# Value-operand buffers of windowed attention: one shared duplicated-high tile, a new zero-padded low tile, later production of both, and reordered second-block transposes

A Trainium2 kernel in raw Bass, reviewed for correctness before it was run.

## The reference

~~~python
import numpy as np
import jax
import jax.numpy as jnp
def _softmax(x, axis=-1):
    return jax.nn.softmax(x, axis=axis)
def _gelu(x):
    return jax.nn.gelu(x, approximate=True)
def _silu(x):
    return jax.nn.silu(x)
def _sigmoid(x):
    return jax.nn.sigmoid(x)
def _layernorm(x, axis=-1, eps=1e-05):
    m = jnp.mean(x, axis=axis, keepdims=True)
    v = jnp.var(x, axis=axis, keepdims=True)
    return (x - m) / jnp.sqrt(v + eps)
def _scatter_add(tgt, idx, src, axis=0):
    return tgt.at[idx].add(src)
def _segment_sum(src, seg, n):
    return jax.ops.segment_sum(src, seg, n)
kernel_name = 'mk_recurrent_d1_jaxref_r8_f4af7a'
def setup_inputs(seed: int=0):
    np.random.seed(seed)
    _w = jnp.asarray
    def _L0_attn_setup():
        import jax, jax.numpy as jnp
        import numpy as np
        HIDDEN = 512
        HEAD_DIM = 128
        N_Q_HEADS = 32
        N_KV_HEADS = 8
        SLIDING_WINDOW = 128
        ROPE_THETA = 10000.0
        BATCH, SEQ = (1, 256)
        def _rope(t, pos):
            d = t.shape[-1]
            half = d // 2
            inv_freq = ROPE_THETA ** (-jnp.arange(half, dtype=jnp.float32) / half)
            ang = pos[:, None].astype(jnp.float32) * inv_freq[None, :]
            cos = jnp.cos(ang)[None, :, None, :]
            sin = jnp.sin(ang)[None, :, None, :]
            t1, t2 = (t[..., :half], t[..., half:])
            return jnp.concatenate([t1 * cos - t2 * sin, t1 * sin + t2 * cos], axis=-1)
        key = jax.random.key(seed)
        ks = jax.random.split(key, 5)
        w_scale = HIDDEN ** (-0.5)
        return {'x': jax.random.normal(ks[0], (BATCH, SEQ, HIDDEN), jnp.float32), 'wq': jax.random.normal(ks[1], (HIDDEN, N_Q_HEADS * HEAD_DIM), jnp.float32) * w_scale, 'wk': jax.random.normal(ks[2], (HIDDEN, N_KV_HEADS * HEAD_DIM), jnp.float32) * w_scale, 'wv': jax.random.normal(ks[3], (HIDDEN, N_KV_HEADS * HEAD_DIM), jnp.float32) * w_scale, 'wo': jax.random.normal(ks[4], (N_Q_HEADS * HEAD_DIM, HIDDEN), jnp.float32) * w_scale}
    _L0_attn_in = _L0_attn_setup()
    def _L0_ffn_setup():
        import jax, jax.numpy as jnp
        import numpy as np
        GROUP = 64
        def dequant_q40(w, s, out_features, in_features):
            msb = w >> 4
            lsb = (w & 15 ^ 8) - 8
            g = jnp.concatenate([msb, lsb], axis=1).reshape(-1, GROUP)
            deq = g.astype(s.dtype) * s[:, None]
            return deq.reshape(out_features, in_features)
        key = jax.random.key(seed)
        ks = jax.random.split(key, 7)
        dim, hidden = (512, 1376)
        B, S = (2, 256)
        def packed(k, din, dout):
            return jax.random.randint(k, (din * dout // GROUP // 2, GROUP), -128, 128, dtype=jnp.int32)
        def scales(k, din, dout):
            return (jax.random.uniform(k, (din * dout // GROUP,), dtype=jnp.float32) + 0.5) * 0.01
        x = jax.random.normal(ks[0], (B, S, dim), dtype=jnp.float32)
        w1 = packed(ks[1], dim, hidden)
        s1 = scales(ks[2], dim, hidden)
        w2 = packed(ks[3], hidden, dim)
        s2 = scales(ks[4], hidden, dim)
        w3 = packed(ks[5], dim, hidden)
        s3 = scales(ks[6], dim, hidden)
        return {'x': x, 'w1': w1, 's1': s1, 'w2': w2, 's2': s2, 'w3': w3, 's3': s3}
    _L0_ffn_in = _L0_ffn_setup()
    _d = {'L0_attn_x': _L0_attn_in['x'], 'L0_attn_wq': _L0_attn_in['wq'], 'L0_attn_wk': _L0_attn_in['wk'], 'L0_attn_wv': _L0_attn_in['wv'], 'L0_attn_wo': _L0_attn_in['wo'], 'L0_ffn_w1': _L0_ffn_in['w1'], 'L0_ffn_s1': _L0_ffn_in['s1'], 'L0_ffn_w2': _L0_ffn_in['w2'], 'L0_ffn_s2': _L0_ffn_in['s2'], 'L0_ffn_w3': _L0_ffn_in['w3'], 'L0_ffn_s3': _L0_ffn_in['s3']}
    _x0 = _d['L0_attn_x']
    _d['L0_attn_x'] = jax.random.normal(jax.random.fold_in(jax.random.key(seed), 1), (4, 256, 512), dtype=_x0.dtype)
    del _x0
    return _d
def reference(L0_attn_x, L0_attn_wq, L0_attn_wk, L0_attn_wv, L0_attn_wo, L0_ffn_w1, L0_ffn_s1, L0_ffn_w2, L0_ffn_s2, L0_ffn_w3, L0_ffn_s3):
    def _L0_attn_ref(x, wq, wk, wv, wo):
        import jax, jax.numpy as jnp
        import numpy as np
        HIDDEN = 512
        HEAD_DIM = 128
        N_Q_HEADS = 32
        N_KV_HEADS = 8
        SLIDING_WINDOW = 128
        ROPE_THETA = 10000.0
        BATCH, SEQ = (1, 256)
        def _rope(t, pos):
            d = t.shape[-1]
            half = d // 2
            inv_freq = ROPE_THETA ** (-jnp.arange(half, dtype=jnp.float32) / half)
            ang = pos[:, None].astype(jnp.float32) * inv_freq[None, :]
            cos = jnp.cos(ang)[None, :, None, :]
            sin = jnp.sin(ang)[None, :, None, :]
            t1, t2 = (t[..., :half], t[..., half:])
            return jnp.concatenate([t1 * cos - t2 * sin, t1 * sin + t2 * cos], axis=-1)
        B, S, _ = x.shape
        G = N_Q_HEADS // N_KV_HEADS
        sm_scale = HEAD_DIM ** (-0.5)
        q = (x @ wq).reshape(B, S, N_Q_HEADS, HEAD_DIM)
        k = (x @ wk).reshape(B, S, N_KV_HEADS, HEAD_DIM)
        v = (x @ wv).reshape(B, S, N_KV_HEADS, HEAD_DIM)
        pos = jnp.arange(S)
        q = _rope(q, pos)
        k = _rope(k, pos)
        qg = q.reshape(B, S, N_KV_HEADS, G, HEAD_DIM)
        scores = jnp.einsum('bqhgd,bshd->bhgqs', qg, k) * sm_scale
        i = pos[:, None]
        j = pos[None, :]
        allowed = (j <= i) & (j > i - SLIDING_WINDOW)
        neg = jnp.finfo(scores.dtype).min
        scores = jnp.where(allowed[None, None, None], scores, neg)
        attn = jax.nn.softmax(scores, axis=-1)
        out = jnp.einsum('bhgqs,bshd->bqhgd', attn, v).reshape(B, S, N_Q_HEADS * HEAD_DIM)
        return out @ wo
    def _L0_ffn_ref(x, w1, s1, w2, s2, w3, s3):
        import jax, jax.numpy as jnp
        import numpy as np
        GROUP = 64
        def dequant_q40(w, s, out_features, in_features):
            msb = w >> 4
            lsb = (w & 15 ^ 8) - 8
            g = jnp.concatenate([msb, lsb], axis=1).reshape(-1, GROUP)
            deq = g.astype(s.dtype) * s[:, None]
            return deq.reshape(out_features, in_features)
        dim = x.shape[-1]
        hidden = w1.shape[0] * w1.shape[1] * 2 // dim
        W1 = dequant_q40(w1, s1, hidden, dim)
        W3 = dequant_q40(w3, s3, hidden, dim)
        W2 = dequant_q40(w2, s2, dim, hidden)
        a = jnp.einsum('bsd,hd->bsh', x, W1)
        b = jnp.einsum('bsd,hd->bsh', x, W3)
        h = jax.nn.silu(a) * b
        return jnp.einsum('bsh,dh->bsd', h, W2)
    x = L0_attn_x
    xn = _layernorm(x, axis=-1)
    s = _L0_attn_ref(xn, L0_attn_wq, L0_attn_wk, L0_attn_wv, L0_attn_wo)
    g = _silu(_L0_ffn_ref(xn, L0_ffn_w1, L0_ffn_s1, L0_ffn_w2, L0_ffn_s2, L0_ffn_w3, L0_ffn_s3))
    x = x + s * g
    return x
_drawn_inputs = setup_inputs
def setup_inputs(seed=0):
    import zlib
    import numpy as np
    out = dict(_drawn_inputs(seed))
    spreads = {}
    factors = {}
    for name, (base, spread) in spreads.items():
        noise = np.random.default_rng([zlib.crc32(name.encode()), seed]).standard_normal(out[name].shape)
        drawn = base * np.exp(spread * noise) if base else spread * noise
        out[name] = jnp.asarray(drawn.astype(out[name].dtype))
    for name, factor in factors.items():
        out[name] = (out[name] * factor).astype(out[name].dtype)
    return out
~~~

## The kernel before

This version passed the check below.

Parts that the change does not touch are left out, as marked.

~~~python
from contextlib import ExitStack
from functools import partial
import numpy as np
import concourse.bass as bass
from concourse import mybir
B, SEQ, D = 4, 256, 512
HD, NQ, NKV = 128, 32, 8
GH = NQ // NKV
HALF = HD // 2
F = 1376
GROUP = 64
P = 128
TOK = B * SEQ
NT = TOK // P
DT = D // P
IT = 512
FT = -(-F // P)
FR = F - (FT - 1) * P
PK = DT * P
FP = FT * P
EPS = 1e-5
SM = float(HD) ** -0.5
NEG = -3.0e38
TOP = 3.0e38
CHUNKS = 5 + GH
RING = CHUNKS
VH = NKV * HD // 2
VU = 4 * NT // 2
W2R = 6
LOWS = CHUNKS - 1
ALL_Y = NT * NKV
C_COS, C_SIN, C_MASK, C_ID, C_W = 0, SEQ, 2 * SEQ, 2 * SEQ + 5 * P, 2 * SEQ + 6 * P
def build(nc, x, wq, wk, wv, wo, w13, s13, w2, s2, const, shifts, out):
    f32, f32r, i32 = mybir.dt.float32, mybir.dt.float32r, mybir.dt.int32
    ALU, ACT = mybir.AluOpType, mybir.ActivationFunctionType
# ... lines 36 to 39 left out
    vals_v = nc.dram_tensor("vals", (TOK, NKV * HD), f32, kind="Internal").ap().rearrange("(t p) n -> p t n", p=P)
    ctx = ExitStack()
    with ctx:
        def sb(name, shape, dt, at=ctx):
            return at.enter_context(nc.sbuf_tensor(name, shape, dt))
        def sem(name):
            return ctx.enter_context(nc.semaphore(name))
# ... lines 47 to 89 left out
        kh = sb("kh", [P, 2, IT], f32r, main)
        kl = sb("kl", [P, 2, IT], f32r, main)
        q = sb("q", [P, GH, IT], f32, main)
        qh = sb("qh", [P, GH, 2, P], f32r, main)
        ql = sb("ql", [P, GH, 2, P], f32r, main)
        probs = sb("probs", [P, 2 * GH, 2 * P], f32, main)
        vraw = sb("vraw", [P, 2, IT // P, HD], f32, main)
        vh = sb("vh", [P, 2, IT // P, HD], f32r, main)
        vl = sb("vl", [P, 2, IT // P, HD], f32r, main)
        vtwice = sb("vtwice", [P, 2, IT // P, HD], f32r, main)
        pace = sb("pace", [P, 4 * GH], f32, main)
        nmx = sb("nmx", [P, 2 * GH, 2], f32, main)
        rsum = sb("rsum", [P, 2 * GH, 2], f32, main)
        rinv = sb("rinv", [P, 2 * GH, 2], f32, main)
        even_ph = sb("even_ph", [P, 64], f32, main)
        ph = sb("ph", [P, 3, GH * P], f32r, main)
        pl = sb("pl", [P, 3, GH * P], f32r, main)
        oh = sb("oh", [P, 4, GH, P], f32r, main)
        woh = sb("woh", [P, GH, D], f32r, main)
# ... lines 109 to 111 left out
        bank = [ctx.enter_context(nc.psum_tensor(f"bank{i}", [P, 512], f32)) for i in range(8)]
        S_B, PJ_B, T_B, O_B = bank[0:2], bank[2:4], bank[4:6], bank[6:8]
        X_B = (0, 1, 6, 7, 0, 1, 6, 7)
        F_B = (7, 6, 1, 0)
# ... lines 116 to 135 left out
        ab_ps, silu_done, h_done, hh_done, hl_done = (
            sem("ab_ps"), sem("silu_done"), sem("h_done"), sem("hh_done"), sem("hl_done"))
        ffn_ps, ffn_read, gate_done = sem("ffn_ps"), sem("ffn_read"), sem("gate_done")
        scores_ps, merged, masked, exp_done, rinv_done, probs_done = (
            sem("scores_ps"), sem("merged"), sem("masked"), sem("exp_done"), sem("rinv_done"), sem("probs_done"))
        probs_last = sem("probs_last")
        proj_ps, cos_done, swapped, sin_done, rope_done = (
            sem("proj_ps"), sem("cos_done"), sem("swapped"), sem("sin_done"), sem("rope_done"))
        khq_done, klq_done = sem("khq_done"), sem("klq_done")
        vh_done, vl_done, kept = sem("vh_done"), sem("vl_done"), sem("kept")
        early_hi, early_lo, kept_early = sem("early_hi"), sem("early_lo"), sem("kept_early")
        pT_ps, ph_done, pl_done = sem("pT_ps"), sem("ph_done"), sem("pl_done")
        o_ps, oh_done, ol_done = sem("o_ps"), sem("oh_done"), sem("ol_done")
        y_ps, acc_done = sem("y_ps"), sem("acc_done")
        wh_done, wl_done, wl_here = sem("wh_done"), sem("wl_done"), sem("wl_here")
        rest_mul, rest_done = sem("rest_mul"), sem("rest_done")
        final, last_final = sem("final"), sem("last_final")
        def wait(eng, s, value):
            if isinstance(value, int) and value <= 0:
# ... lines 155 to 158 left out
        PARTS = ((0,), (1,), (2, 3), (4, 5, 6, 7))
        LN_AT = (0, 4, 8, 14)
        FIRST_LOW = ((0, 0), (0, 1), (1, 0), (1, 1))
        THEN_LOW = ((0, 2), (0, 3), (1, 2), (1, 3))
        HERE = (0, 1, 2, 4, 6)
        THERE = (3, 5, 7)
# ... lines 165 to 182 left out
        def second(ap):
            return ap.rearrange("p (b t n) -> p b t n", b=2, t=2)[:, :, 1, :]
        def early_q(ap):
            return ap.rearrange("p (h t n) -> p h t n", h=GH, t=2)[:, :, 0, :]
        def late_q(ap):
# ... lines 188 to 200 left out
        def _(sp):
# ... lines 202 to 250 left out
            sp.dma_start(cst[:, 0:C_ID], const[:, 0:C_ID]).then_inc(const_in, 16)
            def load_in(slot, g, c):
                src = wk_v[:, :, bass.ds(g * HD, HD)] if c == 0 else \
                    wq_v[:, :, bass.ds(g * (GH * HD) + (c - 1) * HD, HD)]
                sp.dma_start(raw[:, slot, :].rearrange("p (t n) -> p t n", t=DT), src).then_inc(raw_in[slot], 16)
            def load_wo(slot, g, h):
                sp.dma_start(raw[:, slot, :], wo[bass.ds(g * (GH * HD) + h * HD, HD), :]).then_inc(raw_in[slot], 16)
            def load_v(g, bp):
                wait(sp, vl_done, cnt(1, g, bp, -1))
                sp.dma_start(vraw[:, bp, :, :], vals_v[:, bp * (IT // P):(bp + 1) * (IT // P), bass.ds(g * HD, HD)]) \
                    .then_inc(v_in[bp], 16)
            sp.wait_ge(wvl_first, 4)
            sp.wait_ge(wvl_done, 4)
            for t in range(3, FT):
                for m in range(2):
                    load13(t, m)
                load2(t - 2)
                if t == 3:
                    for c in range(5):
# ... lines 270 to 298 left out
            for t in range(NT):
                if t == 5:
                    sp.wait_ge(wl_here, NKV)
                else:
                    sp.wait_ge(wl_done, (in_low(NKV - 1, t) if t < 5 else wo_low(NKV - 1, t - 5)) + 1)
                sp.dma_start(raw[:, t, :], x_v[:, t, :]).then_inc(raw_in[t], 16)
            for t in range(NT - 1):
# ... lines 306 to 316 left out
        def _(pool):
            def w13_first(t, m):
                pool.wait_ge(W13h_done, 2 * t + m + 1)
                nc.gpsimd.tensor_tensor(W13l[:, t, m].rearrange("p t n -> p (t n)"), W13[:, m, :],
                                        W13h[:, t, m].rearrange("p t n -> p (t n)").bitcast(f32),
                                        ALU.subtract).then_inc(W13l_first, 1)
            def hid_lo(t, half):
                n = turn(t, half)
                pool.wait_ge(hh_done, n + 1)
                cols = slice(half * IT, half * IT + IT)
                nc.gpsimd.tensor_tensor(hl[:, t % 4, cols], act_h[:, n % 2, :], hh[:, t % 4, cols].bitcast(f32),
                                        ALU.subtract).then_inc(hl_done, 1)
            def w2_lo(t):
                pool.wait_ge(W2h_done, t + 1)
                nc.gpsimd.tensor_tensor(W2l[:, w2_slot(t), :], W2[:, t % 2, :], W2h[:, w2_slot(t), :].bitcast(f32),
                                        ALU.subtract).then_inc(W2l_done, 1)
            def wv_lo(half, d):
                s = DT * half + d
                pool.wait_ge(wvh_done, s + 1)
                nc.gpsimd.tensor_tensor(wvl[:, half, d, :], raw[:, s, :], wvh[:, half, d, :].bitcast(f32),
                                        ALU.subtract).then_inc(wvl_first, 1)
            nc.gpsimd.memset(idle[:, :], 0.0).then_inc(idle_set, 1)
            pool.wait_ge(xn_here, 1)
            wv_lo(0, 0)
            wv_lo(0, 1)
            pool.wait_ge(wvl_done, 2)
            wv_lo(1, 0)
            wv_lo(1, 1)
# ... lines 345 to 347 left out
            def w_lo(w, slot, hi, lo):
                pool.wait_ge(wh_done, w + 1)
                nc.gpsimd.tensor_tensor(lo, raw[:, slot, :], hi.bitcast(f32), ALU.subtract) \
                    .then_inc(wl_here if slot == 5 else wl_done, 1)
            def flat(ap):
                return ap.rearrange("p t n -> p (t n)")
# ... lines 354 to 364 left out
            def sin_part(g, bp, c):
                s = (5 * bp + c) % 2
                pool.wait_ge(swapped, cnt(5, g, bp, c + 1))
                v = swap[:, s, :].rearrange("p (b n) -> p b n", b=2)
                nc.gpsimd.tensor_tensor(v, v, spread(sin.unsqueeze(1), P, 2, SEQ), ALU.mult).then_inc(sin_done, 1)
                pool.wait_ge(sin_done, cnt(5, g, bp, c + 1))
                pool.wait_ge(cos_done, cnt(5, g, bp, c + 1))
                dst = q[:, c - 1, :] if c else k[:, bp, :]
                nc.gpsimd.tensor_tensor(dst, dst, swap[:, s, :], ALU.add).then_inc(rope_done, 1)
            pool.wait_ge(const_in, 16)
            sin_part(0, 0, 0)
            sin_part(0, 0, 1)
            for h in range(3):
                lo_wo(0, h)
            sin_part(0, 0, 2)
            lo_wo(0, 3)
            sin_part(0, 0, 3)
            sin_part(0, 0, 4)
            sin_part(0, 1, 0)
            def near(g, bp, b):
                late = spread(keep[:, HALF:P].unsqueeze(1), P, GH, HALF)
                early = spread(keep_twice[:, 0:HALF].unsqueeze(1), P, GH, HALF)
                pool.wait_ge(ph_done, cnt(4, g, bp, 2 * b + 2))
                wait(pool, o_ps, cnt(4, g, bp, 2 * b))
                nc.gpsimd.tensor_tensor(late_q(ph[:, 2, :]), late_q(ph[:, 1, :]).bitcast(f32), late,
                                        ALU.mult).then_inc(kept, 1)
                pool.wait_ge(pl_done, cnt(4, g, bp, 2 * b + 2))
                nc.gpsimd.tensor_tensor(late_q(pl[:, 2, :]), late_q(pl[:, 1, :]).bitcast(f32), late,
                                        ALU.mult).then_inc(kept, 1)
                pool.wait_ge(early_hi, cnt(2, g, bp, b + 1))
                pool.wait_ge(early_lo, cnt(2, g, bp, b + 1))
                nc.gpsimd.tensor_tensor(early_q(ph[:, 2, :]), early_q(ph[:, 2, :]).bitcast(f32), early,
                                        ALU.mult).then_inc(kept_early, 1)
            def rest_product(t):
                pool.wait_ge(acc_done, 8 * (NKV - 2) + t + 1)
                pool.wait_ge(gate_done, NT)
                nc.gpsimd.tensor_tensor(acc[:, t, :], acc[:, t, :], gate[:, t, :], ALU.mult).then_inc(rest_mul, 1)
            def rest_sum(t):
                pool.wait_ge(rest_mul, t + 1)
                pool.wait_ge(raw_in[t], raw_use(t, NKV))
                nc.gpsimd.tensor_tensor(acc[:, t, :], acc[:, t, :], raw[:, t, :], ALU.add) \
                    .then_inc(rest_done, 1)
            def add_rest(t):
                pool.wait_ge(acc_done, 8 * (NKV - 1) + t + 1)
                nc.gpsimd.tensor_tensor(gate[:, t, :], gate[:, t, :], acc[:, t, :], ALU.add).then_inc(final, 1)
            def step(g, bp, last):
                ng, nbp = (g, 1) if bp == 0 else (g + 1, 0)
# ... lines 412 to 462 left out
        def _(act):
# ... lines 464 to 577 left out
            def halves(g, bp, c):
                a = 5 * bp + c
                act.wait_ge(proj_ps, cnt(5, g, bp, c + 1))
                wait(act, rope_done, cnt(5, g, bp, c - 1))
                src = PJ_B[a % 2]
                nc.scalar.activation(swap[0:HALF, a % 2, :], src[HALF:P, :], ACT.Copy)
                nc.scalar.activation(swap[HALF:P, a % 2, :], src[0:HALF, :], ACT.Copy).then_inc(swapped, 1)
            def kq_hi(g, bp, c):
                act.wait_ge(rope_done, cnt(5, g, bp, c + 1))
                if c:
                    nc.scalar.activation(qh[:, c - 1], second(q[:, c - 1]), ACT.Copy).then_inc(khq_done, 1)
                else:
                    wait(act, scores_ps, cnt(8, g, bp, -8))
                    nc.scalar.activation(kh[:, bp, :], k[:, bp, :], ACT.Copy).then_inc(khq_done, 1)
            def v_hi(g, bp):
                act.wait_ge(v_in[bp], 16 * (g + 1))
                wait(act, o_ps, cnt(4, g, bp, -4))
                nc.scalar.activation(vh[:, bp, :, :], vraw[:, bp, :, :], ACT.Copy)
                first_rows = vraw[0:HALF, bp, :, :]
                nc.scalar.activation(vtwice[0:HALF, bp, :, :], first_rows, ACT.Copy)
                nc.scalar.activation(vtwice[HALF:P, bp, :, :], first_rows, ACT.Copy).then_inc(vh_done, 1)
            def exps(g, bp, b, h):
                s = 4 * b + h
                act.wait_ge(masked, cnt(8, g, bp, s + 1))
                for i, (c0, c1) in enumerate(((0, P), (P, 2 * P))):
                    e = nc.scalar.activation(probs[:, s, c0:c1], probs[:, s, c0:c1], ACT.Exp,
                                             bias=nmx[:, s, i:i + 1], scale=-1.0, accum_out=rsum[:, s, i:i + 1])
                e.then_inc(exp_done, 1)
            def weigh(g, bp, b, h):
                s = 4 * b + h
# ... lines 608 to 611 left out
                m.then_inc(probs_done, 1)
            def p_hi(g, bp, b, r):
                act.wait_ge(pT_ps, cnt(4, g, bp, 2 * b + r + 1))
                wait(act, o_ps, cnt(4, g, bp, 2 * b))
                nc.scalar.activation(ph[:, r, :], T_B[r][:, :], ACT.Copy).then_inc(ph_done, 1)
                if r == 1:
                    act.wait_ge(ph_done, cnt(4, g, bp, 2 * b + 2))
                    nc.scalar.activation(early_q(ph[0:HALF, 2, :]), early_q(ph[0:HALF, 1, :]).bitcast(f32),
                                         ACT.Copy).then_inc(early_hi, 1)
            def o_hi(g, bp, j):
                act.wait_ge(o_ps, cnt(4, g, bp, j + 1))
                wait(act, y_ps, cnt(4, g, bp, j - 3))
                nc.scalar.activation(oh[:, j].rearrange("p h n -> p (h n)"), O_B[j % 2][:, :],
                                     ACT.Copy).then_inc(oh_done, 1)
            def gates(tiles):
                for t in tiles:
# ... lines 628 to 634 left out
            act.wait_ge(ffn_ps, 5 * NT)
            for h in range(3):
                hi_wo(0, h)
            halves(0, 0, 2)
            v_hi(0, 0)
            gates(range(4))
            hi_wo(0, 3)
            halves(0, 0, 3)
            kq_hi(0, 0, 2)
            halves(0, 0, 4)
            kq_hi(0, 0, 3)
            gates((7, 6, 4))
            kq_hi(0, 0, 4)
            exps(0, 0, 0, 0)
            exps(0, 0, 0, 1)
            exps(0, 0, 0, 2)
            exps(0, 0, 0, 3)
            halves(0, 1, 0)
            def first_step():
# ... lines 654 to 667 left out
                kq_hi(0, 1, 2)
                p_hi(0, 0, 1, 0)
                p_hi(0, 0, 1, 1)
                halves(0, 1, 4)
                kq_hi(0, 1, 3)
                o_hi(0, 0, 2)
                o_hi(0, 0, 3)
                exps(0, 1, 0, 0)
                kq_hi(0, 1, 4)
                for h in range(1, GH):
                    exps(0, 1, 0, h)
                for c in range(5):
                    hi_in(1, c)
                gates((5,))
            def step(g, bp, last):
                ng, nbp = (g, 1) if bp == 0 else (g + 1, 0)
                more = not (last and bp == 1)
                w = bp == 0
                nxt = w and not last
                if not more:
# ... lines 688 to 712 left out
                o_hi(g, bp, 0)
                o_hi(g, bp, 1)
                kq_hi(ng, nbp, 0)
                halves(ng, nbp, 2)
                exps(g, bp, 1, 2)
                exps(g, bp, 1, 3)
                halves(ng, nbp, 3)
                kq_hi(ng, nbp, 1)
                p_hi(g, bp, 1, 0)
                if last:
                    p_hi(g, bp, 1, 1)
                    kq_hi(ng, nbp, 2)
                else:
                    kq_hi(ng, nbp, 2)
                    p_hi(g, bp, 1, 1)
                halves(ng, nbp, 4)
                kq_hi(ng, nbp, 3)
                o_hi(g, bp, 2)
                o_hi(g, bp, 3)
                exps(ng, nbp, 0, 0)
                kq_hi(ng, nbp, 4)
                exps(ng, nbp, 0, 1)
                if last:
                    weigh(ng, nbp, 0, 0)
                    weigh(ng, nbp, 0, 1)
                exps(ng, nbp, 0, 2)
                exps(ng, nbp, 0, 3)
                if last:
                    weigh(ng, nbp, 0, 2)
                    weigh(ng, nbp, 0, 3)
                    exps(ng, nbp, 1, 0)
                    exps(ng, nbp, 1, 1)
                if nxt:
                    for c in range(5):
                        hi_in(g + 1, c)
# ... lines 748 to 756 left out
        def _(dve):
# ... lines 758 to 791 left out
            def norm_here(i):
                dve.wait_ge(ln_small, LN_AT[part_of(i)] + 5)
                nc.vector.tensor_scalar(xn[:, i, :], xn[:, i, :], mv[:, i, 0:1], std[:, 3, i:i + 1],
                                        ALU.subtract, ALU.mult).then_inc(xn_here, 1)
            def two_norms(i):
                dve.wait_ge(ln_small, LN_AT[i] + 4)
                for half, done in enumerate((xn_first, xn_here)):
                    cols = slice(half * D // 2, (half + 1) * D // 2)
                    nc.vector.tensor_scalar(xn[:, i, cols], xn[:, i, cols], mv[:, i, 0:1], std[:, 3, i:i + 1],
                                            ALU.subtract, ALU.mult).then_inc(done, 1)
            def first_x_lo(half):
                ready, done = ((xh_first, xl_first), (xh_done, xl_done))[half]
                dve.wait_ge(ready, 1)
                nc.vector.tensor_tensor(xl[:, 2 * half:2 * half + 2, 0:P],
                                        bank[half][:, half * D // 2:(half + 1) * D // 2].rearrange("p (t n) -> p t n", t=2),
                                        xh[:, 2 * half:2 * half + 2, 0:P].bitcast(f32),
                                        ALU.subtract).then_inc(done, 1)
            def x_lo(i):
                dve.wait_ge(xh_done, i + 1)
                cols = slice(i * P, (i + 1) * P)
                nc.vector.tensor_tensor(xl[:, :, cols], bank[X_B[i]][:, :].rearrange("p (t n) -> p t n", t=DT),
                                        xh[:, :, cols].bitcast(f32), ALU.subtract).then_inc(xl_done, 1)
            def nib13(t, m):
                s = t % 2
# ... lines 816 to 939 left out
            def cos_part(g, bp, c):
# ... lines 941 to 944 left out
                nc.vector.tensor_tensor(dst.rearrange("p (b n) -> p b n", b=2),
                                        PJ_B[(5 * bp + c) % 2][:, :].rearrange("p (b n) -> p b n", b=2),
                                        spread(cos.unsqueeze(1), P, 2, SEQ), ALU.mult).then_inc(cos_done, 1)
            def kq_lo(g, bp, c):
                dve.wait_ge(khq_done, cnt(5, g, bp, c + 1))
                if c:
                    nc.vector.tensor_tensor(ql[:, c - 1], second(q[:, c - 1]), qh[:, c - 1].bitcast(f32),
                                            ALU.subtract).then_inc(klq_done, 1)
                else:
                    nc.vector.tensor_tensor(kl[:, bp, :], k[:, bp, :], kh[:, bp, :].bitcast(f32),
                                            ALU.subtract).then_inc(klq_done, 1)
            def masking(g, bp, b, h0, heads=2):
                wait(dve, pT_ps, cnt(4, g, bp, 2 * b - 2))
# ... lines 958 to 974 left out
            def both(g, bp, b, h0, done=probs_done):
# ... lines 976 to 981 left out
                nc.vector.tensor_tensor(v, v, spread(w, P, 4, P), ALU.mult).then_inc(done, 2)
            def p_lo(g, bp, b, r):
                dve.wait_ge(ph_done, cnt(4, g, bp, 2 * b + r + 1))
                if r == 0:
                    nc.vector.tensor_tensor(late_q(pl[:, 0, :]), late_q(T_B[0][:, :]),
                                            late_q(ph[:, 0, :]).bitcast(f32), ALU.subtract)
                    nc.vector.tensor_tensor(early_q(ph[HALF:P, 0, :]), early_q(T_B[0][0:HALF, :]),
                                            early_q(ph[0:HALF, 0, :]).bitcast(f32), ALU.subtract).then_inc(pl_done, 1)
                    return
                nc.vector.tensor_tensor(pl[:, r, :], T_B[r][:, :], ph[:, r, :].bitcast(f32),
                                        ALU.subtract).then_inc(pl_done, 1)
                nc.vector.tensor_tensor(early_q(ph[HALF:P, 2, :]), early_q(T_B[1][0:HALF, :]),
                                        early_q(ph[0:HALF, 1, :]).bitcast(f32), ALU.subtract).then_inc(early_lo, 1)
            def v_lo(g, bp):
                dve.wait_ge(vh_done, cnt(1, g, bp, 1))
                nc.vector.tensor_tensor(vl[:, bp, :, :], vraw[:, bp, :, :], vh[:, bp, :, :].bitcast(f32),
                                        ALU.subtract).then_inc(vl_done, 1)
            def first_wo_lo(g):
                dve.wait_ge(wh_done, wo_chunk(g, 0) + 1)
                nc.vector.tensor_tensor(wol[:, 0, :], raw[:, 5, :], woh[:, 0, :].bitcast(f32),
                                        ALU.subtract).then_inc(wl_here, 1)
            def o_lo(g, bp, j):
                dve.wait_ge(oh_done, cnt(4, g, bp, j + 1))
                nc.vector.tensor_tensor(ol[:, j].rearrange("p h n -> p (h n)"), O_B[j % 2][:, :],
                                        oh[:, j].rearrange("p h n -> p (h n)").bitcast(f32),
                                        ALU.subtract).then_inc(ol_done, 1)
            def accumulate(g, bp, t):
                dve.wait_ge(y_ps, cnt(4, g, bp, t + 1))
# ... lines 1010 to 1037 left out
            cos_part(0, 0, 0)
            ffn_add(FT // 2 - 1, range(4, 6))
            cos_part(0, 0, 1)
            ffn_add(FT // 2 - 1, range(6, NT))
            kq_lo(0, 0, 0)
            kq_lo(0, 0, 1)
            cos_part(0, 0, 2)
            ffn_add(FT // 2, range(4))
            v_lo(0, 0)
            cos_part(0, 0, 3)
            kq_lo(0, 0, 2)
            ffn_add(FT // 2, (7, 6))
            cos_part(0, 0, 4)
            ffn_add(FT // 2, (4,))
            kq_lo(0, 0, 3)
            masking(0, 0, 0, 0)
            kq_lo(0, 0, 4)
            masking(0, 0, 0, 2)
            both(0, 0, 0, 0)
            def first_step():
# ... lines 1058 to 1080 left out
                cos_part(0, 1, 4)
                o_lo(0, 0, 2)
                o_lo(0, 0, 3)
                kq_lo(0, 1, 3)
                masking(0, 1, 0, 1, 1)
                kq_lo(0, 1, 4)
                accumulate(0, 0, 1)
                masking(0, 1, 0, 2)
                both(0, 1, 0, 0)
                accumulate(0, 0, 2)
                both(0, 1, 0, 2)
                accumulate(0, 0, 3)
            def step(g, bp, last):
                ng, nbp = (g, 1) if bp == 0 else (g + 1, 0)
                more = not (last and bp == 1)
                if not more:
                    p_lo(g, bp, 0, 0)
                    p_lo(g, bp, 0, 1)
                    both(g, bp, 1, 2, probs_last)
# ... lines 1100 to 1124 left out
                masking(g, bp, 1, 2)
                both(g, bp, 1, 2)
                cos_part(ng, nbp, 3)
                kq_lo(ng, nbp, 1)
                if last:
                    finish(0, 0)
                else:
                    accumulate(g, bp, 0)
                p_lo(g, bp, 1, 0)
                if last:
                    p_lo(g, bp, 1, 1)
                    kq_lo(ng, nbp, 2)
                else:
                    kq_lo(ng, nbp, 2)
                    p_lo(g, bp, 1, 1)
                masking(ng, nbp, 0, 0, 1)
                cos_part(ng, nbp, 4)
                o_lo(g, bp, 2)
                o_lo(g, bp, 3)
                kq_lo(ng, nbp, 3)
                masking(ng, nbp, 0, 1, 1)
                kq_lo(ng, nbp, 4)
                if last:
                    inverse(ng, nbp, 0, 0)
                    inverse(ng, nbp, 0, 1)
                    finish(0, 1)
                    masking(ng, nbp, 0, 2)
                    inverse(ng, nbp, 0, 2)
                    inverse(ng, nbp, 0, 3)
                    masking(ng, nbp, 1, 0)
                    finish(0, 2)
                    masking(ng, nbp, 1, 2)
                    inverse(ng, nbp, 1, 0)
                    inverse(ng, nbp, 1, 1)
                    return
                accumulate(g, bp, 1)
                masking(ng, nbp, 0, 2)
                both(ng, nbp, 0, 0)
                accumulate(g, bp, 2)
                both(ng, nbp, 0, 2)
                accumulate(g, bp, 3)
            def group(g, last=False):
                step(g, 0, last)
                step(g, 1, last)
            first_step()
            step(0, 1, False)
            with dve.Fori(1, NKV - 1) as g:
                group(g)
            group(NKV - 1, True)
        @block.tensor
        def _(pe):
# ... lines 1176 to 1224 left out
            def v_cross(n, d):
                i, half = unit(n)
                return nc.tensor.matmul(bank[2 + n % 4][:, :], xl[:, d, i * P:(i + 1) * P], wvh[:, half, d, :],
                                        start=False, stop=False)
            def v_low(n, d):
                i, half = unit(n)
                return nc.tensor.matmul(bank[2 + n % 4][:, :], xh[:, d, i * P:(i + 1) * P], wvl[:, half, d, :],
# ... lines 1232 to 1280 left out
            def v_unit(n, ahead=None):
# ... lines 1282 to 1289 left out
                three(bank[2 + n % 4][:, :], [(xh[:, d, cols], xl[:, d, cols], wvh[:, half, d, :], wvl[:, half, d, :])
                                              for d in range(DT)], {1: ahead} if ahead else None).then_inc(vu_ps, 1)
            def keep_busy(n):
                for _ in range(n):
# ... lines 1294 to 1329 left out
            w2_mult(FT // 2 - 1, (0, 1), range(4))
            def project(g, bp, c, ahead=None):
                if bp == 0:
                    pe.wait_ge(wl_done, in_low(g, c) + 1)
# ... lines 1334 to 1338 left out
            def scores(g, bp, b, h):
                s = 4 * b + h
                if b == 0:
                    pe.wait_ge(rope_done, cnt(5, g, bp, h + 2))
                wait(pe, masked, cnt(8, g, bp, s - 1))
                c = b * SEQ
# ... lines 1345 to 1347 left out
                three(S_B[s % 2][:, P:3 * P], [(qh[:, h, b, :], ql[:, h, b, :], kh[:, bp, c:c + SEQ],
                                                kl[:, bp, c:c + SEQ])]).then_inc(scores_ps, 1)
            def p_turn(g, bp, b, r, end=False):
                if r == 0:
                    pe.wait_ge(probs_done, cnt(8, g, bp, 4 * b + 2))
# ... lines 1353 to 1357 left out
                        if end:
                            pe.wait_ge(probs_last, 2)
                        else:
                            pe.wait_ge(probs_done, cnt(8, g, bp, 4 * b + 4))
                    i = nc.tensor.transpose(T_B[r][:, h * P:(h + 1) * P],
                                            probs[:, 4 * b + h, r * P:(r + 1) * P], ident)
                i.then_inc(pT_ps, 1)
            def attend(g, bp, b, end=False):
                pe.wait_ge(vl_done, cnt(1, g, bp, 1))
                for t in range(2):
                    j = 2 * b + t
                    if b == 1:
                        pe.wait_ge(ol_done, cnt(4, g, bp, t + 1))
                    if b == 0 and t == 0:
                        wait(pe, acc_done, cnt(4, g, bp, -1 if end else 0))
                    elif b == 1 and t == 1 and not end:
                        pe.wait_ge(acc_done, cnt(4, g, bp, 1))
                    pe.wait_ge(pl_done, cnt(4, g, bp, 2 * b + t + 1))
                    near_h, near_l, both_h, both_l = [v[:, bp, 2 * b, :] for v in (vh, vl)] + [p_[:, t, :] for p_ in (ph, pl)]
                    if t == 0:
                        o_early, o_late = early_q(O_B[j % 2][:, :]), late_q(O_B[j % 2][:, :])
                        nc.tensor.matmul(o_early, vtwice[:, bp, 2 * b, :], early_q(both_h), start=True, stop=False)
                        nc.tensor.matmul(o_early, vl[0:HALF, bp, 2 * b, :], early_q(ph[0:HALF, 0, :]),
                                         start=False, stop=True)
                        nc.tensor.matmul(o_late, near_h, late_q(both_h), start=True, stop=False)
                        nc.tensor.matmul(o_late, near_h, late_q(both_l), start=False, stop=False)
                        nc.tensor.matmul(o_late, near_l, late_q(both_h), start=False, stop=True).then_inc(o_ps, 1)
                        continue
                    nc.tensor.matmul(O_B[j % 2][:, :], near_h, both_h, start=True, stop=False)
                    nc.tensor.matmul(O_B[j % 2][:, :], near_h, both_l, start=False, stop=False)
                    nc.tensor.matmul(O_B[j % 2][:, :], near_l, both_h, start=False, stop=False)
                    step_h, step_l = [v[:, bp, 2 * b + 1, :] for v in (vh, vl)]
                    pe.wait_ge(kept, cnt(4, g, bp, 2 * b + 1))
                    o_early, o_late = early_q(O_B[j % 2][:, :]), late_q(O_B[j % 2][:, :])
                    nc.tensor.matmul(o_late, step_h, late_q(ph[:, 2, :]), start=False, stop=False)
                    nc.tensor.matmul(o_late, step_l, late_q(ph[:, 2, :]), start=False, stop=False)
                    pe.wait_ge(kept, cnt(4, g, bp, 2 * b + 2))
                    nc.tensor.matmul(o_late, step_h, late_q(pl[:, 2, :]), start=False, stop=False)
                    pe.wait_ge(kept_early, cnt(2, g, bp, b + 1))
                    nc.tensor.matmul(o_early, vtwice[:, bp, 2 * b + 1, :], early_q(ph[:, 2, :]), start=False, stop=False)
                    nc.tensor.matmul(o_early, vl[0:HALF, bp, 2 * b + 1, :], early_q(ph[0:HALF, 2, :]),
                                     start=False, stop=True).then_inc(o_ps, 1)
            def out_project(g, bp, t, ahead=None):
                pe.wait_ge(ol_done, cnt(4, g, bp, min(t + 2, 4)))
                if t >= 2:
                    pe.wait_ge(acc_done, cnt(4, g, bp, t - 1))
                if bp == 0 and t == 0:
                    pe.wait_ge(wl_here, g + 1)
                    pe.wait_ge(wl_done, wo_low(g, GH - 1) + 1)
                three(y_bank(g, bp, t)[:, :], [(oh[:, t, h, :], ol[:, t, h, :], woh[:, h, :], wol[:, h, :])
# ... lines 1408 to 1439 left out
            def first_step():
                def turned():
                    p_turn(0, 0, 0, 0)
                    p_turn(0, 0, 0, 1)
                scores(0, 0, 1, 0)
                scores(0, 0, 1, 1)
                project(0, 1, 1, {3: turned})
                project(0, 1, 2)
                pe.wait_ge(ffn_read, 6 * NT)
                attend(0, 0, 0)
                scores(0, 0, 1, 2)
                scores(0, 0, 1, 3)
                project(0, 1, 3)
                out_project(0, 0, 0)
                project(0, 1, 4, {1: lambda: p_turn(0, 0, 1, 0), 2: lambda: p_turn(0, 0, 1, 1)})
                scores(0, 1, 0, 0)
                attend(0, 0, 1)
                scores(0, 1, 0, 1)
                out_project(0, 0, 1)
# ... lines 1459 to 1462 left out
            def step(g, bp, last):
# ... lines 1464 to 1478 left out
                scores(g, bp, 1, 0)
                scores(g, bp, 1, 1)
                project(ng, nbp, 1)
                attend(g, bp, 0)
                project(ng, nbp, 2)
                scores(g, bp, 1, 2)
                scores(g, bp, 1, 3)
                project(ng, nbp, 3)
                out_project(g, bp, 0)
                project(ng, nbp, 4, {1: lambda: p_turn(g, bp, 1, 0), 2: lambda: p_turn(g, bp, 1, 1)})
                scores(ng, nbp, 0, 0)
                attend(g, bp, 1)
                scores(ng, nbp, 0, 1)
                out_project(g, bp, 1)
                scores(ng, nbp, 0, 2)
                scores(ng, nbp, 0, 3)
                if last:
                    def first_two():
                        scores(ng, nbp, 1, 0)
# ... lines 1498 to 1544 left out
def kernel(**inputs):
# ... lines 1546 to 1554 left out
    for name, a in [(n, own["L0_attn_" + n]) for n in ("x", "wq", "wk", "wv", "wo")] + [
# ... lines 1556 to 1559 left out
        args.append(nc.dram_tensor(f"in_{name}", a.shape, _mybir.dt.from_np(a.dtype), kind="ExternalInput").ap())
    args.append(nc.dram_tensor("out_0", (B, SEQ, D), _mybir.dt.float32, kind="ExternalOutput").ap())
# ... lines 1562 to 1565 left out
~~~

## The change

The early-query products in `attend` should contract over all 128 partitions, so the 64-row operand `vl[0:HALF]` gives way to `vlow`, which holds the low parts of V in its first 64 rows and zeros below. `vtwice` drops to one buffer, which pays for `vlow`. Both are filled by the new helpers `v_twice` and `v_low` late in the preceding step, once the previous attention has finished, and this shortens `v_hi`. The second block's two transposes are also issued together, with `p_hi` and `p_lo` consuming them ahead of the third key/query split.

~~~diff
--- before.py
+++ after.py
@@ -95,9 +95,10 @@
         probs = sb("probs", [P, 2 * GH, 2 * P], f32, main)
         vraw = sb("vraw", [P, 2, IT // P, HD], f32, main)
         vh = sb("vh", [P, 2, IT // P, HD], f32r, main)
         vl = sb("vl", [P, 2, IT // P, HD], f32r, main)
-        vtwice = sb("vtwice", [P, 2, IT // P, HD], f32r, main)
+        vtwice = sb("vtwice", [P, IT // P, HD], f32r, main)
+        vlow = sb("vlow", [P, IT // P, HD], f32r, main)
         pace = sb("pace", [P, 4 * GH], f32, main)
         nmx = sb("nmx", [P, 2 * GH, 2], f32, main)
         rsum = sb("rsum", [P, 2 * GH, 2], f32, main)
         rinv = sb("rinv", [P, 2 * GH, 2], f32, main)
@@ -141,8 +142,9 @@
         probs_last = sem("probs_last")
         proj_ps, cos_done, swapped, sin_done, rope_done = (
             sem("proj_ps"), sem("cos_done"), sem("swapped"), sem("sin_done"), sem("rope_done"))
         khq_done, klq_done = sem("khq_done"), sem("klq_done")
+        twice_done, low_done, low_rows = sem("twice_done"), sem("low_done"), sem("low_rows")
         vh_done, vl_done, kept = sem("vh_done"), sem("vl_done"), sem("kept")
         early_hi, early_lo, kept_early = sem("early_hi"), sem("early_lo"), sem("kept_early")
         pT_ps, ph_done, pl_done = sem("pT_ps"), sem("ph_done"), sem("pl_done")
         o_ps, oh_done, ol_done = sem("o_ps"), sem("oh_done"), sem("ol_done")
@@ -256,8 +258,10 @@
             def load_wo(slot, g, h):
                 sp.dma_start(raw[:, slot, :], wo[bass.ds(g * (GH * HD) + h * HD, HD), :]).then_inc(raw_in[slot], 16)
             def load_v(g, bp):
                 wait(sp, vl_done, cnt(1, g, bp, -1))
+                wait(sp, twice_done, cnt(1, g, bp, -1))
+                wait(sp, low_done, cnt(1, g, bp, -1))
                 sp.dma_start(vraw[:, bp, :, :], vals_v[:, bp * (IT // P):(bp + 1) * (IT // P), bass.ds(g * HD, HD)]) \
                     .then_inc(v_in[bp], 16)
             sp.wait_ge(wvl_first, 4)
             sp.wait_ge(wvl_done, 4)
@@ -379,8 +383,11 @@
             sin_part(0, 0, 2)
             lo_wo(0, 3)
             sin_part(0, 0, 3)
             sin_part(0, 0, 4)
+            pool.wait_ge(rope_done, 5)
+            nc.gpsimd.memset(vlow[HALF:P, :, :].bitcast(f32), 0.0).then_inc(low_rows, 1)
+            pool.wait_ge(low_rows, 1)
             sin_part(0, 1, 0)
             def near(g, bp, b):
                 late = spread(keep[:, HALF:P].unsqueeze(1), P, GH, HALF)
                 early = spread(keep_twice[:, 0:HALF].unsqueeze(1), P, GH, HALF)
@@ -591,12 +598,13 @@
                     nc.scalar.activation(kh[:, bp, :], k[:, bp, :], ACT.Copy).then_inc(khq_done, 1)
             def v_hi(g, bp):
                 act.wait_ge(v_in[bp], 16 * (g + 1))
                 wait(act, o_ps, cnt(4, g, bp, -4))
-                nc.scalar.activation(vh[:, bp, :, :], vraw[:, bp, :, :], ACT.Copy)
-                first_rows = vraw[0:HALF, bp, :, :]
-                nc.scalar.activation(vtwice[0:HALF, bp, :, :], first_rows, ACT.Copy)
-                nc.scalar.activation(vtwice[HALF:P, bp, :, :], first_rows, ACT.Copy).then_inc(vh_done, 1)
+                nc.scalar.activation(vh[:, bp, :, :], vraw[:, bp, :, :], ACT.Copy).then_inc(vh_done, 1)
+            def v_twice(g, bp):
+                wait(act, o_ps, cnt(4, g, bp, 0))
+                nc.scalar.activation(vtwice[0:HALF, :, :], vraw[0:HALF, bp, :, :], ACT.Copy)
+                nc.scalar.activation(vtwice[HALF:P, :, :], vraw[0:HALF, bp, :, :], ACT.Copy).then_inc(twice_done, 1)
             def exps(g, bp, b, h):
                 s = 4 * b + h
                 act.wait_ge(masked, cnt(8, g, bp, s + 1))
                 for i, (c0, c1) in enumerate(((0, P), (P, 2 * P))):
@@ -640,8 +648,9 @@
             gates(range(4))
             hi_wo(0, 3)
             halves(0, 0, 3)
             kq_hi(0, 0, 2)
+            v_twice(0, 0)
             halves(0, 0, 4)
             kq_hi(0, 0, 3)
             gates((7, 6, 4))
             kq_hi(0, 0, 4)
@@ -673,10 +682,12 @@
                 o_hi(0, 0, 2)
                 o_hi(0, 0, 3)
                 exps(0, 1, 0, 0)
                 kq_hi(0, 1, 4)
-                for h in range(1, GH):
-                    exps(0, 1, 0, h)
+                exps(0, 1, 0, 1)
+                v_twice(0, 1)
+                exps(0, 1, 0, 2)
+                exps(0, 1, 0, 3)
                 for c in range(5):
                     hi_in(1, c)
                 gates((5,))
             def step(g, bp, last):
@@ -718,14 +729,10 @@
                 exps(g, bp, 1, 3)
                 halves(ng, nbp, 3)
                 kq_hi(ng, nbp, 1)
                 p_hi(g, bp, 1, 0)
-                if last:
-                    p_hi(g, bp, 1, 1)
-                    kq_hi(ng, nbp, 2)
-                else:
-                    kq_hi(ng, nbp, 2)
-                    p_hi(g, bp, 1, 1)
+                p_hi(g, bp, 1, 1)
+                kq_hi(ng, nbp, 2)
                 halves(ng, nbp, 4)
                 kq_hi(ng, nbp, 3)
                 o_hi(g, bp, 2)
                 o_hi(g, bp, 3)
@@ -734,8 +741,9 @@
                 exps(ng, nbp, 0, 1)
                 if last:
                     weigh(ng, nbp, 0, 0)
                     weigh(ng, nbp, 0, 1)
+                v_twice(ng, nbp)
                 exps(ng, nbp, 0, 2)
                 exps(ng, nbp, 0, 3)
                 if last:
                     weigh(ng, nbp, 0, 2)
@@ -995,8 +1003,13 @@
             def v_lo(g, bp):
                 dve.wait_ge(vh_done, cnt(1, g, bp, 1))
                 nc.vector.tensor_tensor(vl[:, bp, :, :], vraw[:, bp, :, :], vh[:, bp, :, :].bitcast(f32),
                                         ALU.subtract).then_inc(vl_done, 1)
+            def v_low(g, bp):
+                dve.wait_ge(vh_done, cnt(1, g, bp, 1))
+                wait(dve, o_ps, cnt(4, g, bp, 0))
+                nc.vector.tensor_tensor(vlow[0:HALF, :, :], vraw[0:HALF, bp, :, :], vh[0:HALF, bp, :, :].bitcast(f32),
+                                        ALU.subtract).then_inc(low_done, 1)
             def first_wo_lo(g):
                 dve.wait_ge(wh_done, wo_chunk(g, 0) + 1)
                 nc.vector.tensor_tensor(wol[:, 0, :], raw[:, 5, :], woh[:, 0, :].bitcast(f32),
                                         ALU.subtract).then_inc(wl_here, 1)
@@ -1043,8 +1056,9 @@
             kq_lo(0, 0, 1)
             cos_part(0, 0, 2)
             ffn_add(FT // 2, range(4))
             v_lo(0, 0)
+            v_low(0, 0)
             cos_part(0, 0, 3)
             kq_lo(0, 0, 2)
             ffn_add(FT // 2, (7, 6))
             cos_part(0, 0, 4)
@@ -1086,8 +1100,9 @@
                 kq_lo(0, 1, 4)
                 accumulate(0, 0, 1)
                 masking(0, 1, 0, 2)
                 both(0, 1, 0, 0)
+                v_low(0, 1)
                 accumulate(0, 0, 2)
                 both(0, 1, 0, 2)
                 accumulate(0, 0, 3)
             def step(g, bp, last):
@@ -1130,14 +1145,10 @@
                     finish(0, 0)
                 else:
                     accumulate(g, bp, 0)
                 p_lo(g, bp, 1, 0)
-                if last:
-                    p_lo(g, bp, 1, 1)
-                    kq_lo(ng, nbp, 2)
-                else:
-                    kq_lo(ng, nbp, 2)
-                    p_lo(g, bp, 1, 1)
+                p_lo(g, bp, 1, 1)
+                kq_lo(ng, nbp, 2)
                 masking(ng, nbp, 0, 0, 1)
                 cos_part(ng, nbp, 4)
                 o_lo(g, bp, 2)
                 o_lo(g, bp, 3)
@@ -1147,8 +1158,9 @@
                 if last:
                     inverse(ng, nbp, 0, 0)
                     inverse(ng, nbp, 0, 1)
                     finish(0, 1)
+                    v_low(ng, nbp)
                     masking(ng, nbp, 0, 2)
                     inverse(ng, nbp, 0, 2)
                     inverse(ng, nbp, 0, 3)
                     masking(ng, nbp, 1, 0)
@@ -1159,8 +1171,9 @@
                     return
                 accumulate(g, bp, 1)
                 masking(ng, nbp, 0, 2)
                 both(ng, nbp, 0, 0)
+                v_low(ng, nbp)
                 accumulate(g, bp, 2)
                 both(ng, nbp, 0, 2)
                 accumulate(g, bp, 3)
             def group(g, last=False):
@@ -1363,8 +1376,11 @@
                                             probs[:, 4 * b + h, r * P:(r + 1) * P], ident)
                 i.then_inc(pT_ps, 1)
             def attend(g, bp, b, end=False):
                 pe.wait_ge(vl_done, cnt(1, g, bp, 1))
+                if b == 0:
+                    pe.wait_ge(twice_done, cnt(1, g, bp, 1))
+                    pe.wait_ge(low_done, cnt(1, g, bp, 1))
                 for t in range(2):
                     j = 2 * b + t
                     if b == 1:
                         pe.wait_ge(ol_done, cnt(4, g, bp, t + 1))
@@ -1375,10 +1391,10 @@
                     pe.wait_ge(pl_done, cnt(4, g, bp, 2 * b + t + 1))
                     near_h, near_l, both_h, both_l = [v[:, bp, 2 * b, :] for v in (vh, vl)] + [p_[:, t, :] for p_ in (ph, pl)]
                     if t == 0:
                         o_early, o_late = early_q(O_B[j % 2][:, :]), late_q(O_B[j % 2][:, :])
-                        nc.tensor.matmul(o_early, vtwice[:, bp, 2 * b, :], early_q(both_h), start=True, stop=False)
-                        nc.tensor.matmul(o_early, vl[0:HALF, bp, 2 * b, :], early_q(ph[0:HALF, 0, :]),
+                        nc.tensor.matmul(o_early, vtwice[:, 2 * b, :], early_q(both_h), start=True, stop=False)
+                        nc.tensor.matmul(o_early, vlow[:, 2 * b, :], early_q(both_h),
                                          start=False, stop=True)
                         nc.tensor.matmul(o_late, near_h, late_q(both_h), start=True, stop=False)
                         nc.tensor.matmul(o_late, near_h, late_q(both_l), start=False, stop=False)
                         nc.tensor.matmul(o_late, near_l, late_q(both_h), start=False, stop=True).then_inc(o_ps, 1)
@@ -1393,10 +1409,10 @@
                     nc.tensor.matmul(o_late, step_l, late_q(ph[:, 2, :]), start=False, stop=False)
                     pe.wait_ge(kept, cnt(4, g, bp, 2 * b + 2))
                     nc.tensor.matmul(o_late, step_h, late_q(pl[:, 2, :]), start=False, stop=False)
                     pe.wait_ge(kept_early, cnt(2, g, bp, b + 1))
-                    nc.tensor.matmul(o_early, vtwice[:, bp, 2 * b + 1, :], early_q(ph[:, 2, :]), start=False, stop=False)
-                    nc.tensor.matmul(o_early, vl[0:HALF, bp, 2 * b + 1, :], early_q(ph[0:HALF, 2, :]),
+                    nc.tensor.matmul(o_early, vtwice[:, 2 * b + 1, :], early_q(ph[:, 2, :]), start=False, stop=False)
+                    nc.tensor.matmul(o_early, vlow[:, 2 * b + 1, :], early_q(ph[:, 2, :]),
                                      start=False, stop=True).then_inc(o_ps, 1)
             def out_project(g, bp, t, ahead=None):
                 pe.wait_ge(ol_done, cnt(4, g, bp, min(t + 2, 4)))
                 if t >= 2:
@@ -1445,8 +1461,9 @@
                 scores(0, 0, 1, 1)
                 project(0, 1, 1, {3: turned})
                 project(0, 1, 2)
                 pe.wait_ge(ffn_read, 6 * NT)
+                pe.wait_ge(low_rows, 1)
                 attend(0, 0, 0)
                 scores(0, 0, 1, 2)
                 scores(0, 0, 1, 3)
                 project(0, 1, 3)
@@ -1484,9 +1501,12 @@
                 scores(g, bp, 1, 2)
                 scores(g, bp, 1, 3)
                 project(ng, nbp, 3)
                 out_project(g, bp, 0)
-                project(ng, nbp, 4, {1: lambda: p_turn(g, bp, 1, 0), 2: lambda: p_turn(g, bp, 1, 1)})
+                def second_turn():
+                    p_turn(g, bp, 1, 0)
+                    p_turn(g, bp, 1, 1)
+                project(ng, nbp, 4, {1: second_turn})
                 scores(ng, nbp, 0, 0)
                 attend(g, bp, 1)
                 scores(ng, nbp, 0, 1)
                 out_project(g, bp, 1)
~~~

## The check

The check is the build for the chip, then a run in the instruction-level simulator with its race detector on. The run must end, and the outputs must be finite and agree with the reference within bounds. The ways it can end:

A. it passes
B. a data race: two accesses to the same memory (SBUF, PSUM or DRAM) that nothing orders, a PSUM bank conflict among them
C. a semaphore race: a wait that different increments can meet, or an increment or clear that is not ordered with a wait and can change what the wait sees
D. deadlock or hang: instructions wait on each other for ever, whether the build finds the cycle, the simulator stops, or the run times out
E. NaN or inf turns up in an output or on the way
F. wrong values: finite, but they differ from the reference by more than the check allows
G. a read of memory that was never written or still holds another tile's data, or an access out of bounds
H. the build refuses the kernel: no space, an operand or instruction that the hardware rules do not allow, or a check of the builder such as low-precision accumulation
I. the chip stops the program with an error

## The review, before the run

Number the steps n = 2g+bp, so `cnt(k, g, bp, e)` is kn+e.

**`vtwice`, now one buffer.** ACT writes it in `v_twice(n)` and PE reads it in all four parts of `attend(n)`. For the write after read, `wait(act, o_ps, cnt(4, g, bp, 0))` asks for 4n, which is every part of step n-1. The fourth increment sits on that step's last matmul. In each tail `o_hi(g, bp, 3)` has already waited for the same count, so nothing new can block. For the read after write, `attend` waits `twice_done` ≥ n+1 at `b == 0`, and `b == 1` follows on the same engine.

**`vlow` rows 0–63.** DVE writes them in `v_low(n)` under the same `o_ps` ≥ 4n. PE waits `low_done` ≥ n+1.

**`vlow` rows 64–127.** One Pool memset covers all four blocks. PE waits `low_rows` ≥ 1 before its first `attend`, and nothing writes these rows again. The preceding `pool.wait_ge(rope_done, 5)` matches exactly five `sin_part` calls.

**Trips.** `v_twice` and `v_low` each run for (0,0), for (0,1) in `first_step`, and once in every step that has a successor. That gives 16 each, against 16 steps. In the last group `v_low(ng, nbp)` comes before the `return`. Each new semaphore has one incrementing engine.

**`vraw`.** It gains two late readers. `load_v(n)` now also waits `twice_done` and `low_done` ≥ n-1, which means step n-2, the last user of that half. `v_twice` relies on the `v_in` wait of the earlier `v_hi` on ACT. `v_low` gets the same through `vh_done`.

**`vh`.** `v_low(n)` reads it late. `v_hi(n+2)` waits `o_ps` ≥ 4(n+1), and the PE passed `low_done` ≥ n+1 before reaching that count. The order is therefore transitive.

**Deadlock.** `v_twice` waits only on the previous step's attention, and `v_low` also on `vh_done`. SP may block in `load_v(g+1, 1)` until the tail of step (g,0), but `hi_in(g+1, c)` comes after `v_twice` on ACT. The order `p_hi(1,1)` before `kq_hi(2)`, and likewise for `p_lo` and `kq_lo`, is the one the `last` branch already used. `second_turn` issues the second transpose earlier in `project(ng, nbp, 4)`. Its data needs `probs_done`, which `both(g, bp, 1, 2)` gives before any of the moved DVE work. T_B[1]'s old readers finished before the end of `attend(g, bp, 0)`, through `kept_early`.

**Numerics.** Rows 64–127 of `early_q(both_h)` and of `early_q(ph[:, 2, :])` hold finite low parts of the probabilities. Zero times these adds nothing, and rows 0–63 give the old product. The `pl_done` and `kept_early` waits already covered all 128 rows for the neighbouring matmul. Start flags are unchanged: at t=0 the early group ends before `o_late` restarts the bank. The Trainium skill's page "PSUM — Partial Sum Buffer" says such a start clears bits, not data.

**Space and shapes.** Old `vtwice` was 4 KiB per partition; the two new tiles are 2 KiB each, so later addresses do not move. `v_low`'s operands are all [64, 4, 128] starting at partition 0.

**Least trust.** The memset writes through `vlow[HALF:P, :, :].bitcast(f32)` into a float32r matmul operand, while the other writers shown into float32r operands write float32r. A builder rule on float32r producers would refuse it, though the zeros themselves are exact. Second, `vlow` takes what was probably the second half of old `vtwice`, and `v_low(0, 0)` touches it earlier than before, during the final FFN round. DVE has by then consumed that round's first four tiles, and ACT was already overwriting neighbouring `main` tiles at `ffn_ps` ≥ 5·NT. The earlier tenants should be dead by then. The layout lines are not shown, so this is inference.

A 64%, B 9%, C 2%, D 5%, E 1%, F 4%, G 2%, H 12%, I 1%

Forecast: A

## The result

The version passed the check. It also gave the right result on a Trainium2 chip.

## An earlier try

An earlier version of this change failed with a data race:

~~~text
RaceCondition: Serialization hazard (Pool instruction with Q7 core 4 writing SBUF partitions 64-79 then Pool instruction with Q7 core 0 writing SBUF partitions 64-79): the earlier instruction is Pool instruction #66 and engine Pool is only synchronized with Pool instructions through #65 when the current instruction issues; two Q7 cores both reading, or both writing, the same 16 SBUF partitions at the same time can corrupt data and hang the Pool engine (seen on trn2 hardware). Make the Pool engine wait for the earlier instruction's completion before it issues the current one.
Earlier instruction:
I-558 :  PL TensorTensor wait:S[cos_done]>=5 out=[dt.float32@q_set+1536:[[2048, 128], [1, 512]]] in=[dt.float32@q_set+1536:[[2048, 128], [1, 512]], dt.float32@swap_set:[[1024, 128], [1, 512]]] op=AluOpType.add  update:S[rope_done]++1
Current instruction:
I-559 :  PL Memset out=[dt.float32@vlow_set+32768:[[512, 64], [1, 512]]] mode=Const constant=0  update:S[low_rows]++1
~~~

From that version to this one:

~~~diff
--- before.py
+++ after.py
@@ -378,19 +378,21 @@
             pool.wait_ge(const_in, 16)
             sin_part(0, 0, 0)
             sin_part(0, 0, 1)
             for h in range(3):
                 lo_wo(0, h)
             sin_part(0, 0, 2)
             lo_wo(0, 3)
             sin_part(0, 0, 3)
             sin_part(0, 0, 4)
+            pool.wait_ge(rope_done, 5)
             nc.gpsimd.memset(vlow[HALF:P, :, :].bitcast(f32), 0.0).then_inc(low_rows, 1)
+            pool.wait_ge(low_rows, 1)
             sin_part(0, 1, 0)
             def near(g, bp, b):
                 late = spread(keep[:, HALF:P].unsqueeze(1), P, GH, HALF)
                 early = spread(keep_twice[:, 0:HALF].unsqueeze(1), P, GH, HALF)
                 pool.wait_ge(ph_done, cnt(4, g, bp, 2 * b + 2))
                 wait(pool, o_ps, cnt(4, g, bp, 2 * b))
                 nc.gpsimd.tensor_tensor(late_q(ph[:, 2, :]), late_q(ph[:, 1, :]).bitcast(f32), late,
                                         ALU.mult).then_inc(kept, 1)
                 pool.wait_ge(pl_done, cnt(4, g, bp, 2 * b + 2))
~~~

## Which parts matter

Each of these was run through the same check:

- the change without its part at lines 1379 to 1488 (from `nc.tensor.matmul(o_early, vtwice[:, bp, 2 * b, :], early_q(both_h), st`) of the kernel before: was refused by the build ("IndexError: too many indices for AP: access pattern is 3-dimensional, but 4 were indexed /   line 1187, in build: @block.tensor /   line 1524, in _: first_step()")

## Why

**The memset and its Pool neighbours.** The earlier try decides this place. It had the same `nc.gpsimd.memset(vlow[HALF:P, :, :].bitcast(f32), 0.0)` without the two Pool waits, and the detector stopped at it.

The two instructions share no bytes: one writes `q_set`, the other `vlow_set`. They share partitions 64-79. In the message the add reaches them with Q7 core 4 and the memset with core 0, so cores appear to be counted from an instruction's first partition. The page "GPSIMD Engine Reference" of the Trainium skill says that consecutive Pool instructions are no barrier between Q7 cores.

The add is the last instruction of `sin_part(0, 0, 4)`, since its wait is `cos_done` at 5. Five `sin_part` calls precede the memset and each adds one to `rope_done`, so `pool.wait_ge(rope_done, 5)` covers the last add. A wait for 4 would leave that add open.

`pool.wait_ge(low_rows, 1)` gives the same protection before `sin_part(0, 1, 0)`, which spans all 128 partitions again. Neither wait was run alone.

Neither wait can hang. The five increments come from earlier Pool code, and the memset supplies the second wait's count itself.

**The zeros before their first use.** At `t == 0`, `attend(0, 0, 0)` reads all 128 rows of the first block of `vlow`, before any wait on `kept`. In `first_step`, `pe.wait_ge(low_rows, 1)` stands before that call and orders the read. Nothing shown writes these rows again. Without the zeros, `attend` would read upper 64 rows that still hold another tile's data (not run).

**One `vtwice` and one `vlow` for all steps.** The definition of `cnt` is left out; its uses fit k·n + e with n = 2g + bp. `v_twice` and `v_low` wait for `o_ps` at `cnt(4, g, bp, 0)`, which is all four parts of the step before. PE waits for `twice_done` and `low_done` at n + 1 before it reads. A wait taken over from the two-buffer form, with -4 in place of 0, would ask only for step n-2. At the present call sites after the first, `o_hi` of the previous step's last part has already waited for 4n on ACT, and `o_lo` has done so on DVE through `oh_done`, so there the written wait repeats an order that already holds (not run).

**`vraw` and `vh`, now read later.** `load_v` gained waits for `twice_done` and `low_done` at n - 1, which cover step n - 2, the last user of that half. With only the old `vl_done` wait, nothing in `load_v` would hold the DMA back from the two new readers (not run; the calls of `load_v` are left out). `v_hi(n+2)` waits for `o_ps` at 4(n + 1), and PE passed `low_done` at n + 1 before reaching that count.

**The product.** Rows 0–63 of `vlow` meet the same high probabilities as before. Rows 64–127 are zero and meet finite low parts, so they add nothing. Those rows were already waited for, because the neighbouring `vtwice` matmul reads the same moving operand.

**Order of the second block.** `p_hi(g, bp, 1, 1)` and `p_lo(g, bp, 1, 1)` now precede the split of `c = 2` in `step` whether or not `last` is true; `first_step` keeps its order. The old code already used this order when `last` was true.

**What the evidence does not settle.** The run without the part at lines 1379 to 1488 was refused because `vtwice` had lost a dimension. It shows that the parts belong together and says nothing of order. No run tests the new `vraw` waits or `second_turn` on its own. The pass shows that the `bitcast(f32)` memset is accepted here and that no reuse of earlier memory raced, but the layout lines are left out.

## On a chip

The result states that this version also gave the right result on a Trainium2 chip, so the values are confirmed there. A right result does not show on the chip that each wait is needed, and nothing shown tells whether the chip run was repeated or timed.

## The review in hindsight

The forecast was right. The step that decided it was the pairing of waits with counts: `o_ps` at 4n before the single buffers are refilled, `twice_done` and `low_done` at n + 1 before they are read, and n - 1 for the reload of `vraw`. The worry about float32r was fairly held open and did not come true.

There is one real flaw. The review says: "The preceding `pool.wait_ge(rope_done, 5)` matches exactly five `sin_part` calls." It counts the wait but never says what it protects, and it does not mention the `pool.wait_ge(low_rows, 1)` on Pool at all. As to order, the memset was treated as a question of who reads `vlow`.

The code showed more: a Pool instruction starting at `HALF` and covering 64 partitions sits between two Pool instructions covering 128. With the Pool engine's Q7 cores not held back by program order, that is the place where the earlier try raced. In this version both waits stand there, so the place is sound, but it deserved a check of its own beside the dtype of the memset and the reuse of memory.

## What to carry to other kernels

When an instruction on the Pool engine starts at a different partition from its neighbours there and reaches some of the same partitions, check for a semaphore wait or an explicit drain on both sides, even if the instructions share no bytes. The earlier try shows that two writes to different buffers in the same partitions, made by different Q7 cores, can be refused as a race. When a double buffer becomes single, or a reader moves later, recount the waits of every writer of that buffer and of its sources.
